# A change to a kernel

A Trainium2 kernel in raw Bass for eight cores. Each change is traced through the code before it is run; then its result is given, and at the end why.

## The inputs

From the reference program:

~~~python
kernel_name = 'mk_seq_preln_d1_jaxref_r8_7c46b5'
~~~

The reference program's inputs, by name, type and shape, before any split over the cores:

~~~text
L0_attn_x: float32 [1, 2048, 128]
L0_attn_Wq: float32 [128, 128]
L0_attn_Wkv: float32 [256, 128]
L0_attn_Wo: float32 [128, 128]
L0_ffn_w_gate: float32 [352, 128]
L0_ffn_w_up: float32 [352, 128]
L0_ffn_w_down: float32 [128, 352]
~~~

## The kernel

This version passes the check below. Parts that the changes do not touch are left out, as marked.

~~~python
from contextlib import ExitStack
import concourse.bass as bass
from concourse import mybir
F32 = mybir.dt.float32
BF16 = mybir.dt.bfloat16
I32 = mybir.dt.int32
U32 = mybir.dt.uint32
ALU = mybir.AluOpType
ACT = mybir.ActivationFunctionType
AX_X = mybir.AxisListType.X
P = 128
CORES = 8
N, D = 2048, 128
HEADS, DH = 16, 8
PAIRS = HEADS // 2
INNER = 352
BLOCK = 16
LN_EPS = 1e-5
DEN_EPS = 1e-8
MASKED = -3.0e38
CHUNK = 512
TILES = CHUNK // P
CHUNKS = N // CHUNK
KEY_TILES = N // P
OWN = N // CORES
SEGS = OWN // P
SUB = P // CORES
SUBS = OWN // SUB
GROUP = 2 * SUB
STRIP = GROUP * CORES
GROUPS = P // GROUP
QUAD = 4
QUADS = HEADS // QUAD
PARTS_MAX = 4
Q_PARTS = (0, 0, 1, 1, 0, 2)
K_PARTS = (0, 1, 0, 1, 2, 0)
PRODUCTS = len(Q_PARTS)
MAX_ROW = 2 * DH * PRODUCTS
ONES_BY_VEC = 3
BANKS = 7
ACC_BANK = BANKS
P_RING = 12
HALF = INNER // 2
EXPONENT = 0x7F800000
ROUND_BASE = 1.5 * 2.0 ** 22
TIE_DOWN = 1.0 - 2.0 ** -22
W_ROWS = 88
W_TILES = 2 * INNER // W_ROWS
W_JOBS = W_TILES // 2
Q_STEPS = 9
WARM_UP = 40
WARM_STEP = 3
DOWN_ROWS = HALF // 2
DOWN_TILES = INNER // DOWN_ROWS
RUNS = [((0,), 0), ((0,), 1), ((0, 1), 2), ((0, 1), 3), ((1,), 0), ((1,), 1)]
UNITS = [(s, g) for segs, g in RUNS for s in segs]
SETUPS = ("q", *range(CHUNKS))
SPLIT_ON_VEC = ("q", 0, 1)
POOL_STEPS = (6, 7, 8)
ACT_LOADS = (1,)
POOL_SPREADS = (("q", 1), (0, 2), (0, 5), (1, 1), (2, 1), (2, 2))
def block_no(b):
    return SETUPS.index(b)
def block_tiles(b):
    return SEGS if b == "q" else TILES
def quant_engine(job, i):
    return "pool" if i in POOL_STEPS and not (job[0] in "xh" and job[1] == SEGS - 1) else "vec"
def spread_queue(b, r):
    return "pool" if (b, r) in POOL_SPREADS else "sync"
def score_banks(s):
    whole = []
    for r in range(GROUPS):
        keys = STRIP * (GROUPS * s + r + 1)
        for n in range(keys // CHUNK):
            whole.append((r, n * CHUNK, CHUNK, (n + 1) * CHUNK == keys, n))
    whole.sort(key=lambda piece: piece[4])
    groups = [whole[i:i + 2] for i in range(0, len(whole), 2)]
    groups.append([(r, STRIP * (GROUPS * s + r), STRIP, True, PARTS_MAX - 1) for r in range(0, GROUPS, 2)])
    return sorted(groups, key=bank_chunk)
def banks_of(group):
    return sum(w for _, _, w, _, _ in group) // CHUNK
def bank_chunk(group):
    return max((k0 + w - 1) // CHUNK for _, k0, w, _, _ in group)
def prob_subs(run, kt):
    segs = RUNS[run][0]
    return range(max(segs[0] * SUBS // SEGS, kt), (segs[-1] + 1) * SUBS // SEGS)
def prob_width(run, kt):
    return SUB * len(prob_subs(run, kt))
def key_tiles(run):
    return (RUNS[run][0][-1] + 1) * KEY_TILES // SEGS
def on_diagonal(run, kt):
    return kt >= RUNS[run][0][0] * KEY_TILES // SEGS
def heads_at_once(run, kt):
    return QUAD if QUAD * prob_width(run, kt) <= CHUNK else QUAD // 2
def run_of(s, g):
    return next(i for i, (segs, quad) in enumerate(RUNS) if quad == g and s in segs)
ENGINES = ("pe", "act", "vec", "pool", "sp", "dma")
START = {"pe": 6.6, "act": 1.0, "vec": 4.3, "pool": 2.7, "sp": 0.7, "dma": 0.9}
ISSUE_EACH = 0.016
LATENCY = 0.2
SAME_ENGINE = 0.1
LOAD_LATENCY = 2.2
DMA_LATENCY = 1.3
DMA_US = 0.6
POOL_DMA_US = 0.8
ISSUE_US = 0.42
SPREAD_US = 0.55
LOAD_US = {"q": 0.6, "w": 1.2, "wf": 2.4}
CHUNK_LOAD_US = 1.25
SCORE_US = {1: 0.65, 2: 1.18}
QUANT_US = (0.33, 0.08, 0.12, 0.25, 0.16, 0.16, 0.25, 0.25, 0.25)
JOBS = [("w", r) for r in range(W_JOBS)] + [("wd", r) for r in range(2)]
JOBS += [(name, m, half) for name in "xh" for m in range(SEGS) for half in range(2)]
STAGES = {
    "load_w": (("act", ISSUE_US), ("dma", LOAD_US["w"])), "load_wf": (("sp", 2 * ISSUE_US), ("dma", LOAD_US["wf"])),
    "warm": (("pe", 0.165),), "qp_zero": (("pool", 1.85),), "ones": (("act", 5.6),),
    "counts": (("pool", 0.25),), "ln_rstd": (("pool", 1.2),),
    "proj_v": (("pe", 0.87), ("act", 0.5)), "part_1": (("act", 0.52),), "part_2": (("act", 0.52),),
    "max": (("vec", 0.1), ("pool", 0.9)), "max_T": (("pe", 0.25), ("act", 0.55)),
    "acc": (("act", 0.2),), "out_T": (("pe", 0.11), ("vec", 0.5)), "attn_T": (("pe", 0.11), ("act", 0.2)),
    "out_proj": (("pe", 0.22), ("vec", 0.2)), "f_stats": (("vec", 0.4),), "f_rstd": (("pool", 1.2),),
    "f_norm": (("vec", 0.26),), "f_T": (("pe", 0.11), ("act", 0.2)), "gate_up": (("pe", 0.6), ("act", 0.25), ("vec", 0.55)),
    "h_T": (("pe", 0.22), ("act", 0.28)), "down_0": (("pe", 0.43),), "down": (("pe", 0.43), ("vec", 0.2), ("sp", DMA_US)),
    "w_T": (("pe", 0.45), ("act", 0.4)), "wd_T": (("pe", 0.43), ("act", 0.5)),
}
SHARED_USERS = {"x_T", "proj", "proj_v", "max_T", "out_T", "attn_T", "out_proj", "f_T", "gate_up", "h_T", "down_0", "down",
                "w_T", "wd_T"}
NO_BANK = {"pv", "warm", "down"}
IN_ORDER = {"load", "counts", "ln_stats", "ln_rstd", "ln_norm", "proj", "rest_1", "part_2", "part_3", "max"}
BANK_SHARE = {"score": 2, "prob": 5}
BANK_SLACK = 0.3
def spreads(b, queue=None):
    which = Q_PARTS if b == "q" else K_PARTS
    return [(r, part) for r, part in enumerate(which) if queue in (None, spread_queue(b, r))]
def whole_in_bank(b):
    return b in SPLIT_ON_VEC[1:]
def stages(step):
    kind, *a = step
    if kind == "score":
        u, j = a
        group = score_banks(UNITS[u][0])[j]
        return ("pe", 0.215 * banks_of(group) + 0.107 * sum(diag for *_, diag, _ in group)), ("vec", SCORE_US[banks_of(group)])
    if kind == "pv":
        return ("pe", max(QUAD * prob_width(*a) / 2400, 4 * QUAD * ISSUE_EACH)),
    if kind == "prob":
        run, kt, _ = a
        heads, n = heads_at_once(run, kt), prob_width(run, kt)
        on_pe = ("pe", max(heads * n / 2400, 4 * heads * ISSUE_EACH))
        return (on_pe, ("act", 0.08 + heads * n / 1200)) + ((("pool", 0.25),) if on_diagonal(run, kt) else ())
    if kind == "quant":
        job, i = a
        by = quant_engine(job, i)
        width = {"x": 0.25, "h": 0.72, "w": 1.0, "wd": 0.72}[job[0]]
        return (by, (0.06 + QUANT_US[i] * width) * (1 if by == "vec" else 2.6)),
    if kind == "load":
        return ("act" if a[0] in ACT_LOADS else "sp", ISSUE_US), ("dma", LOAD_US.get(a[0], CHUNK_LOAD_US))
    if kind == "spread":
        return (("sp", DMA_US) if spread_queue(*a) == "sync" else ("pool", POOL_DMA_US)), ("dma", SPREAD_US)
    if kind in ("ln_stats", "ln_norm"):
        return ("vec", 0.12 + 0.28 * block_tiles(a[0]) if kind == "ln_stats" else 0.26 * block_tiles(a[0])),
    if kind == "x_T":
        return ("pe", 0.11 * block_tiles(a[0])), ("act", 0.05 + 0.11 * block_tiles(a[0]))
    if kind == "proj":
# ... lines 164 to 166 left out
    if kind in ("rest_1", "part_3"):
        return ("vec" if a[0] in SPLIT_ON_VEC else "pool", 0.6 if a[0] in SPLIT_ON_VEC else 1.25),
    return STAGES[kind]
def drained_by(step):
    if step[0] == "proj" and whole_in_bank(step[1]):
        return ("rest_1", step[1]), "vec"
    if step[0] in ("score", "out_T", "out_proj", "gate_up", "down") or step == ("proj", "q"):
        return step, "vec"
    return step, "act"
def needs(step, eng):
    kind, *a = step
    def after(*before, extra=0.0, by=None):
        return [(before, by or stages(before)[-1][0], extra)]
    if kind == "load" and a[0] in ACT_LOADS and eng == "act":
# ... lines 181 to 190 left out
    if kind == "proj" and a[0] == "q" and eng == "pe":
        return after("x_T", "q") + after("load_w", extra=LOAD_LATENCY)
    if kind == "counts" and a[0] == 0:
        return after("load_w", extra=LOAD_LATENCY)
    if kind == "spread" and eng != "dma":
        b, r = a
        part = (Q_PARTS if b == "q" else K_PARTS)[r]
        first = ("part_1" if b == "q" else "proj", b)
        part_there = [(first, "act", 0.0)] if part == 0 else after(("part_2", "part_3")[part - 1], b)
        return part_there + (after("qp_zero") if b == "q" else [])
    if kind == "score" and eng == "pe":
        blocks = ["q", bank_chunk(score_banks(UNITS[a[0]][0])[a[1]])]
        return after("ones") + [need for b in blocks for r, _ in spreads(b) for need in after("spread", b, r, extra=DMA_LATENCY)]
    if kind == "max" and eng == "vec":
        return [need for j in range(len(score_banks(UNITS[a[0]][0]))) for need in after("score", a[0], j)]
    if kind == "prob":
        segs, g = RUNS[a[0]]
        if eng == "pe":
            return [need for s in segs for need in after("max_T", UNITS.index((s, g)))]
        i = PROBS.index(tuple(a))
        return after("pv", *PROBS[i - P_RING][:2]) if eng == "act" and i >= P_RING else []
# ... lines 212 to 221 left out
        job, i = a
        if i > 0:
            return after("quant", job, i - 1, extra=SAME_ENGINE)
        if job[0] in "xh":
# ... lines 226 to 244 left out
    if kind in chain and eng == stages(step)[0][0]:
        return after(chain[kind], *a)
    return []
WARM_STEPS = [(where, i) for where, count in (("start", 64), ("x", 26), ("h", 26)) for i in range(count)]
PROBS = [(run, kt, h) for run in range(len(RUNS)) for kt in range(key_tiles(run))
         for h in range(0, QUAD, heads_at_once(run, kt))]
PRODUCTS_OF = list(dict.fromkeys(p[:2] for p in PROBS))
def all_steps():
    steps = [(kind, b) for kind in ("load", "ln_stats", "ln_rstd", "ln_norm", "x_T", "proj", "rest_1", "part_2", "part_3")
             for b in SETUPS]
    steps += [(kind, c) for kind in ("counts", "proj_v") for c in range(CHUNKS)]
    steps += [("warm", *w) for w in WARM_STEPS]
    steps += [("qp_zero",), ("ones",), ("load_w",), ("load_wf",), ("part_1", "q"), ("w_T", 0), ("w_T", 1), ("wd_T",)]
    steps += [("spread", b, r) for part in range(3) for b in SETUPS for r, p in spreads(b) if p == part]
    steps += [("score", u, j) for u, (s, _) in enumerate(UNITS) for j in range(len(score_banks(s)))]
    steps += [("prob", *p) for p in PROBS] + [("pv", *p) for p in PRODUCTS_OF]
    steps += [(kind, u) for kind in ("max", "max_T") for u in range(len(UNITS))]
    steps += [(kind, run) for kind in ("acc", "out_T") for run in range(len(RUNS))]
    steps += [("quant", job, i) for job in JOBS for i in range(Q_STEPS)]
    steps += [(kind, m) for kind in ("attn_T", "out_proj", "f_stats", "f_rstd", "f_norm", "f_T", "down_0", "down")
              for m in range(SEGS)]
    return steps + [(kind, m, half) for kind in ("gate_up", "h_T") for m in range(SEGS) for half in range(2)]
URGENT = -100.0
URGENT_PATIENCE = 0.6
PATIENCE = {"pe": 0.13, "act": 0.58, "vec": 0.03, "pool": 0.19, "sp": 0.07, "dma": 0.0}
RANK = {"score": -5.81, "max": -20.66, "ffn": 6.82, "weights": 41.99, "setup": (-15.0, -14.0, -13.0, -12.0, -11.0), "proj_v": 5.9,
        "pv_lag": -0.43}
def first_unit(run):
    segs, g = RUNS[run]
    return UNITS.index((segs[0], g))
def rank(step):
# ... lines 276 to 279 left out
    if kind in ("max", "max_T"):
        return a[0] + RANK["max"]
    if kind in ("prob", "pv"):
        return first_unit(a[0]) + len(RUNS[a[0]][0]) * a[1] / key_tiles(a[0]) - (RANK["pv_lag"] if kind == "pv" else 0)
    if kind in ("acc", "out_T"):
        return first_unit(a[0]) - 2.0
    if kind == "quant":
        job, i = a
        if job[0] in ("w", "wd"):
            return RANK["weights"] + 0.01 * JOBS.index(job)
        return RANK["ffn"] if job[1] < SEGS - 1 else URGENT + 0.1 * job[2]
    if kind in ("w_T", "wd_T", "load_wf"):
        return RANK["weights"]
    if step == ("f_norm", SEGS - 1):
        return URGENT - 1
    if kind in ("attn_T", "out_proj", "f_stats", "f_rstd", "f_norm", "f_T", "gate_up", "h_T", "down_0", "down"):
        return RANK["ffn"] if a[0] < SEGS - 1 else URGENT
    if kind == "warm":
        return 1000.0
    if kind in ("load_w", "qp_zero", "ones"):
        return RANK["setup"][0] - 1.0
    if kind in ("proj_v", "counts"):
        return RANK["setup"][block_no(a[0])] + RANK["proj_v"]
    return RANK["setup"][block_no(a[0])]
def banks_needed(step):
    return banks_of(score_banks(UNITS[step[1]][0])[step[2]]) if step[0] == "score" else 1
def find_banks(count, free_at):
    places = []
    for first in range(0, BANKS - count + 1, count):
# ... lines 309 to 316 left out
    at, (_, first) = min((p for p in places if p[0] <= soon + BANK_SLACK), key=lambda p: p[1]) if count == 1 else min(places)
    return at, first
def make_orders():
    steps = all_steps()
    tasks = [(step, eng) for step in steps for eng, _ in stages(step)]
    time_of = {(step, eng): us for step in steps for eng, us in stages(step)}
    before, followers = {}, {task: [] for task in tasks}
    for step in steps:
        engines = [eng for eng, _ in stages(step)]
        for i, eng in enumerate(engines):
# ... lines 327 to 331 left out
    for kind in IN_ORDER:
        fixed.append([s for s in steps if s[0] == kind])
# ... lines 334 to 339 left out
        for t, _ in need:
# ... lines 341 to 346 left out
    frees, bank_of, held_before, in_use = {}, {}, {}, dict.fromkeys(BANK_SHARE, 0)
    to_reduce = []
    def release(task):
        ready = max([ends[t] + extra for t, extra in before[task]], default=0.0)
        open_tasks[task[1]].append((ready, task[0]))
# ... lines 352 to 356 left out
        for eng in ENGINES:
# ... lines 358 to 376 left out
        start, eng, step = best
# ... lines 378 to 407 left out
def bass_preln_attention_fp4_ffn(nc, x_keys, x_own, w_attn, w_gate_up, w_down, out):
    orders, bank_of, held_before = make_orders()
    def numbers(eng, *kinds):
        return {s: i for i, s in enumerate(s for s in orders[eng] if s[0] in kinds)}
# ... lines 412 to 418 left out
    for eng in ("vec", "pool"):
# ... lines 420 to 422 left out
    for eng in ("act", "vec"):
        drains = [users_by_drain[s, eng] for s in orders[eng] if (s, eng) in users_by_drain]
        drain_no.update({s: (eng, i + 1) for i, s in enumerate(drains)})
    with ExitStack() as ctx:
        def sb(name, shape, dt):
            return ctx.enter_context(nc.sbuf_tensor(name, shape, dt))
        def sem(name):
            return ctx.enter_context(nc.semaphore(name))
        QP = sb("QP", [P, PAIRS, 2, OWN], BF16)
        KP = sb("KP", [P, PAIRS, N], BF16)
# ... lines 433 to 438 left out
        wd_in = sb("wd_in", [P, INNER], F32)
        wgu_T = sb("wgu_T", [P, 2 * INNER], F32)
        wd_T = sb("wd_T", [DOWN_ROWS, DOWN_TILES, P], F32)
        ident = sb("ident", [P, P], F32)
        ident_b = sb("ident_b", [P, P], BF16)
        strip_mask = sb("strip_mask", [P, STRIP], BF16)
        head_scale = sb("head_scale", [P, 2], F32)
        minus_half = sb("minus_half", [P, TILES], F32)
        blocks_n = len(SETUPS)
        stats = sb("stats", [P, blocks_n, TILES, 6], F32)
        mean_var = sb("mean_var", [P, blocks_n, TILES, 2], F32)
        var_eps = sb("var_eps", [P, blocks_n, TILES], F32)
        rstd = sb("rstd", [P, blocks_n, TILES], F32)
# ... lines 452 to 464 left out
        attn_T = sb("attn_T", [P, SEGS, P], F32)
        x1 = sb("x1", [P, SEGS, D], F32)
        f_stats = sb("f_stats", [P, SEGS, 6], F32)
        f_mean_var = sb("f_mean_var", [P, SEGS, 2], F32)
        f_var_eps = sb("f_var_eps", [P, SEGS], F32)
        f_rstd = sb("f_rstd", [P, SEGS], F32)
# ... lines 471 to 479 left out
        ps = ctx.enter_context(nc.psum_tensor("ps", [P, 8, CHUNK], F32))
# ... lines 481 to 485 left out
        consts_ready, idents_ready = sem("consts_ready"), sem("idents_ready")
        qp_cleared, maxima_cleared, acc_cleared = sem("qp_cleared"), sem("maxima_cleared"), sem("acc_cleared")
# ... lines 488 to 496 left out
        rest_done = {by: sem(f"rest_done_{by}") for by in ("vec", "pool")}
        part3_done = {by: sem(f"part3_done_{by}") for by in ("vec", "pool")}
        qk_spread = {b: sem(f"qk_spread_{b}") for b in SETUPS}
        qk_spread_2 = {b: sem(f"qk_spread_2_{b}") for b in SETUPS}
        score_filled, score_reduced = sem("score_filled"), sem("score_reduced")
# ... lines 502 to 507 left out
        quant_done = {"vec": sem("quant_done_vec"), "pool": sem("quant_done_pool")}
        tanh_done, silu_done = sem("tanh_done"), sem("silu_done")
        y_stored = sem("y_stored")
        def filled(step):
            return shared_no[step] + 1
        def wait_drained(eng, step):
            if step[0] == "score":
                eng.wait_ge(score_reduced, score_no[step] + 1)
            elif step[0] == "prob":
                eng.wait_ge(prob_done, prob_no[step] + 1)
            else:
                by, n = drain_no[step]
                eng.wait_ge(shared_drained[by], n)
        def wait_quant(eng, job, i=Q_STEPS - 1):
            by, n = step_done[job, i]
            eng.wait_ge(quant_done[by], n)
        def wait_spread(eng, b):
            eng.wait_ge(qk_spread[b], 16 * len(spreads(b, "sync")))
            if spreads(b, "pool"):
                eng.wait_ge(qk_spread_2[b], 16 * len(spreads(b, "pool")))
        def tiles_until(b):
            return sum(block_tiles(k) for k in SETUPS[:block_no(b) + 1])
        def blocks(ap):
            return ap.rearrange("p (b k) -> p b k", k=BLOCK)
# ... lines 532 to 544 left out
        def split_by(b):
            return "vec" if b in SPLIT_ON_VEC else "pool"
        def split_count(b):
            return sum(split_by(k) == split_by(b) for k in SETUPS[:block_no(b) + 1])
        def split(eng, unit, step):
            kind, b = step
            n, slot = block_no(b), block_no(b)
            if kind == "rest_1":
# ... lines 553 to 555 left out
                    unit.tensor_tensor(qk_rest[:, slot], ps[:, bank_of["proj", b]], parts[:, slot, 0],
                                       ALU.subtract).then_inc(shared_drained["vec"], 1)
                else:
                    wait_drained(eng, ("proj", b))
                    unit.tensor_tensor(whole, whole, parts[:, slot, 0], ALU.subtract).then_inc(rest_done[split_by(b)], 1)
            else:
                eng.wait_ge(part2_done, n + 1)
                unit.tensor_tensor(parts[:, slot, 2], qk_rest[:, slot], parts[:, slot, 1],
                                   ALU.subtract).then_inc(part3_done[split_by(b)], 1)
        def wait_rest(eng, b):
            if whole_in_bank(b):
                wait_drained(eng, ("proj", b))
            else:
                same = [k for k in SETUPS if split_by(k) == split_by(b) and not whole_in_bank(k)]
                eng.wait_ge(rest_done[split_by(b)], same.index(b) + 1)
        def wait_part(eng, b, part):
            if b == "q":
                eng.wait_ge(qp_cleared, 1)
            if part < 2:
                eng.wait_ge((part1_done, part2_done)[part], block_no(b) + 1)
            else:
                eng.wait_ge(part3_done[split_by(b)], split_count(b))
        def spread_to(b):
            if b == "q":
                return QP[:].rearrange("p a h i -> p a (h i)"), Q_PARTS
            return KP[:, :, b * CHUNK:(b + 1) * CHUNK], K_PARTS
        def quantise(eng, unit, job, i):
            data, a, m, (amax, scale, inv), rows, nb = quant_views(job)
            def per_block(ap):
                return ap.unsqueeze(2).broadcast_to([rows, nb, BLOCK])
            if i > 0:
                wait_quant(eng, job, i - 1)
            else:
# ... lines 589 to 592 left out
                else:
                    wait_drained(eng, ("gate_up", *job[1:]))
            if i == 0:
                ins = unit.tensor_reduce(amax, blocks(data), AX_X, ALU.max, apply_absolute_value=True)
# ... lines 597 to 611 left out
            else:
                ins = unit.tensor_tensor(blocks(data), blocks(a), per_block(scale), ALU.mult)
            ins.then_inc(quant_done[step_done[job, i][0]], 1)
        out_view = out.rearrange("(t p) d -> t p d", p=P)
        block = ctx.enter_context(nc.Block())
        @block.sync
        def _(sp):
            for step in orders["sp"]:
                kind, *a = step
                if kind == "load" and a[0] == "q":
                    sp.dma_start(x_q[:], x_own).then_inc(xq_loaded, 16)
                elif kind == "load":
                    c = a[0]
                    sp.dma_start(x_sb[:, c], x_keys[c]).then_inc(x_loaded[c], 16)
                elif kind == "load_wf":
                    sp.dma_start(wgu_in[:], w_gate_up).then_inc(wf_loaded, 16)
                    sp.dma_start(wd_in[:], w_down).then_inc(wf_loaded, 16)
                elif kind == "spread":
                    b, r = a
                    dst, which = spread_to(b)
                    wait_part(sp, b, which[r])
                    sp.dma_start(dst[r:MAX_ROW:PRODUCTS], parts[:, block_no(b), which[r]]).then_inc(qk_spread[b], 16)
                elif kind == "down":
                    m = a[0]
                    wait_drained(sp, step)
                    sp.dma_start(out_view[m], y_sb[:, m]).then_inc(y_stored, 16)
            sp.wait_ge(y_stored, 16 * SEGS)
        @block.gpsimd
        def _(pool):
            chain = [0]
            def link(ins):
                chain[0] += 1
                ins.then_inc(pool_chain, 1)
                return chain[0]
            nc.gpsimd.memset(minus_half[:], -0.5)
# ... lines 647 to 651 left out
            pool.wait_ge(pool_chain, a)
            nc.gpsimd.tensor_copy(ident_b[:], ident[:]).then_inc(idents_ready, 1)
            pool.wait_ge(pool_chain, b)
            nc.gpsimd.affine_select(out=strip_mask[:], in_=strip_mask[:], compare_op=ALU.is_ge, fill=MASKED,
                                    base=CORES - 1, pattern=[[-1, STRIP]], channel_multiplier=CORES).then_inc(consts_ready, 1)
            for step in orders["pool"]:
                kind, *a = step
# ... lines 659 to 716 left out
        def _(act):
            for step in orders["act"]:
# ... lines 719 to 737 left out
                elif kind == "acc":
# ... lines 739 to 741 left out
                    if run > 0:
                        act.wait_ge(shared_filled, filled(("out_T", run - 1)))
                    nc.scalar.copy(acc_sb[:, 0:segs].rearrange("p s i -> p (s i)"),
                                   ps[:, ACC_BANK, 0:segs * P]).then_inc(acc_drained, 1)
                elif kind == "part_1":
                    wait_drained(act, ("proj", "q"))
                    nc.scalar.copy(parts[:, 0, 0], qk_rest[:, 0]).then_inc(part1_done, 1)
                elif kind == "part_2":
                    b = a[0]
                    wait_rest(act, b)
                    nc.scalar.copy(parts[:, block_no(b), 1], qk_rest[:, block_no(b)]).then_inc(part2_done, 1)
                elif kind == "proj":
                    b = a[0]
                    n, slot = block_no(b), block_no(b)
                    bank = bank_of[step]
                    act.wait_ge(shared_filled, filled(step))
                    nc.scalar.copy(parts[:, slot, 0], ps[:, bank]).then_inc(part1_done, 1)
                    if not whole_in_bank(b):
                        nc.scalar.copy(qk_rest[:, slot], ps[:, bank]).then_inc(shared_drained["act"], 1)
                elif kind == "gate_up":
                    m, half = a
                    bank = bank_of[step]
                    act.wait_ge(shared_filled, filled(step))
                    nc.scalar.activation(th[:, m, half * HALF:(half + 1) * HALF], ps[:, bank, 0:HALF], ACT.Tanh,
                                         scale=0.5).then_inc(tanh_done, 1)
                elif kind in ("x_T", "proj_v", "max_T", "attn_T", "f_T", "h_T", "w_T", "wd_T"):
                    bank = bank_of[step]
                    src = ps[:, bank, :]
                    act.wait_ge(shared_filled, filled(step))
                    if kind == "x_T":
                        n, w = block_no(a[0]), block_tiles(a[0]) * P
                        last = nc.scalar.copy(xn_T[:, n, 0:w], src[:, 0:w])
                    elif kind == "proj_v":
                        c = a[0]
                        heads = src.rearrange("p (t h d) -> p t h d", t=TILES, d=DH)
                        first = c * TILES
                        if c == 0:
                            act.wait_ge(w_loaded, 16)
# ... lines 780 to 796 left out
                    else:
                        dst = hq_T[:, a[0], 2 * a[1]:2 * a[1] + 2] if kind == "h_T" else wd_T[:]
                        tiles = 2 if kind == "h_T" else DOWN_TILES
                        last = nc.scalar.copy(dst, ps[0:DOWN_ROWS, bank, 0:tiles * P].rearrange("p (j i) -> p j i", i=P))
                    last.then_inc(shared_drained["act"], 1)
        @block.vector
        def _(vec):
            nc.vector.memset(ps[:, ACC_BANK, 0:OWN], 0.0).then_inc(acc_cleared, 1)
            half_rows = P // 2
            for head in range(2):
                for col in range(2):
                    nc.vector.memset(head_scale[head * half_rows:(head + 1) * half_rows, col:col + 1],
                                     DH ** -0.5 if head == col else 0.0).then_inc(scale_set, 1)
            for pairs in (slice(0, 1), slice(1, ONES_BY_VEC)):
                nc.vector.memset(KP[MAX_ROW:P, pairs].bitcast(U32), 0x3F803F80).then_inc(ones_set, 1)
            nc.vector.memset(part_max[:], MASKED).then_inc(maxima_cleared, 1)
            for step in orders["vec"]:
                kind, *a = step
                if kind == "score":
                    u, j = a
                    i = score_no[step]
                    group = score_banks(UNITS[u][0])[j]
                    w, first = group[0][2], bank_of[step]
                    maxima = part_max[:, u].rearrange("p r n -> p (r n)")
                    slots = [r * PARTS_MAX + n for r, _, _, _, n in group]
                    vec.wait_ge(score_filled, i + 1)
                    if i == 0:
                        vec.wait_ge(maxima_cleared, 1)
                    pieces = ps[:, first:first + banks_of(group)].rearrange("p b (a w) -> p (b a) w", w=w)
                    ins = nc.vector.tensor_reduce(maxima[:, slots[0]:slots[-1] + 1:slots[1] - slots[0]], pieces, AX_X, ALU.max)
                    ins.then_inc(score_reduced, 1)
                elif kind == "max":
                    u = a[0]
                    vec.wait_ge(score_reduced, last_score[u])
                    nc.vector.tensor_reduce(neg_max[:, u], part_max[:, u], AX_X, ALU.max, negate=True).then_inc(neg_max_done, 1)
                elif kind == "ln_stats":
                    b = a[0]
# ... lines 834 to 839 left out
                    for t in range(block_tiles(b)):
                        nc.vector.bn_stats(stats[:, n, t], tokens[:, t]).then_inc(stats_done, 1)
                    vec.wait_ge(stats_done, until)
                    for t in range(block_tiles(b)):
                        nc.vector.bn_aggr(mean_var[:, n, t], stats[:, n, t]).then_inc(means_done, 1)
                elif kind == "ln_norm":
                    b = a[0]
# ... lines 847 to 862 left out
                elif kind == "out_T":
# ... lines 864 to 867 left out
                    heads = ps[:, bank, 0:n * P].rearrange("p (s h r) -> p s h r", s=n, h=QUAD)
                    nc.vector.tensor_scalar(den[:, run, 0:n], heads[:, :, :, DH], DEN_EPS, None, ALU.add).then_inc(den_done, 1)
                    vec.wait_ge(den_done, run + 1)
                    nc.vector.reciprocal(rden[:, run, 0:n], den[:, run, 0:n]).then_inc(rden_done, 1)
                    vec.wait_ge(rden_done, run + 1)
                    for i, s in enumerate(segs):
                        ins = nc.vector.tensor_tensor(
                            attn[:, s, g * QUAD * DH:(g + 1) * QUAD * DH].rearrange("p (h d) -> p h d", d=DH),
                            heads[:, i, :, 0:DH], rden[:, run, i].unsqueeze(2).broadcast_to([P, QUAD, DH]), ALU.mult)
                    ins.then_inc(shared_drained["vec"], 1)
                elif kind == "out_proj":
                    m = a[0]
                    bank = bank_of[step]
                    vec.wait_ge(shared_filled, filled(step))
                    nc.vector.tensor_tensor(x1[:, m], ps[:, bank, 0:D], x_q[:, m], ALU.add).then_inc(shared_drained["vec"], 1)
                elif kind == "f_stats":
                    m = a[0]
                    wait_drained(vec, ("out_proj", m))
                    nc.vector.bn_stats(f_stats[:, m], x1[:, m]).then_inc(f_stats_done, 1)
                    vec.wait_ge(f_stats_done, m + 1)
                    nc.vector.bn_aggr(f_mean_var[:, m], f_stats[:, m]).then_inc(f_means_done, 1)
                elif kind == "f_norm":
                    m = a[0]
# ... lines 891 to 895 left out
                elif kind == "gate_up":
# ... lines 897 to 900 left out
                    nc.vector.scalar_tensor_tensor(out=th[:, m, cols], in0=th[:, m, cols], scalar=1.0,
                                                   in1=ps[:, bank, 0:HALF], op0=ALU.add, op1=ALU.mult).then_inc(silu_done, 1)
                    vec.wait_ge(silu_done, silu_no[step] + 1)
                    nc.vector.scalar_tensor_tensor(out=hg[:, m, cols], in0=th[:, m, cols], scalar=0.5,
                                                   in1=ps[:, bank, HALF:INNER], op0=ALU.mult,
                                                   op1=ALU.mult).then_inc(shared_drained["vec"], 1)
                elif kind == "down":
                    m = a[0]
                    bank = bank_of[step]
                    vec.wait_ge(shared_filled, filled(step))
                    nc.vector.tensor_tensor(y_sb[:, m], ps[:, bank, 0:D], x1[:, m], ALU.add).then_inc(shared_drained["vec"], 1)
        @block.tensor
        def _(pe):
            def take(step):
                for user in held_before.get(step, ()):
                    wait_drained(pe, user)
                return bank_of[step]
            pe.wait_ge(idents_ready, 1)
            def idle(products):
                for _ in range(products):
                    pe.matmul(ps[:, ACC_BANK, OWN:OWN + P], ident_b[:], ident_b[:], start=True, stop=True, skip_group_check=True)
# ... lines 922 to 924 left out
            for step in orders["pe"]:
                kind, *a = step
                if kind == "score":
                    u, j = a
                    s, g = UNITS[u]
                    i = score_no[step]
                    banks = score_banks(s)[j]
                    if i == 0:
                        wait_spread(pe, "q")
                        pe.wait_ge(qp_cleared, 1)
                        pe.wait_ge(consts_ready, 1)
                        pe.wait_ge(ones_set, 2)
                        pe.wait_ge(ones_copied, 1)
                    for c in range(bank_chunk(banks) + 1):
                        if c not in chunks_seen:
                            chunks_seen.add(c)
                            wait_spread(pe, c)
                    first, at = take(step), 0
                    for r, k0, w, diagonal, _ in banks:
                        slot, col = first + at // CHUNK, at % CHUNK
                        at += w
                        sub = 2 * (GROUPS * s + r)
                        for h in range(QUAD):
                            k, head = divmod(h, 2)
                            mm = pe.matmul(ps[GROUP * h:GROUP * (h + 1), slot, col:col + w], QP[:, 2 * g + k, head, sub * SUB:(sub + 2) * SUB],
                                           KP[:, 2 * g + k, k0:k0 + w], start=(col == 0), stop=True, skip_group_check=True)
                        col += w
                        if diagonal:
                            for h in range(QUAD):
                                mm = pe.matmul(ps[GROUP * h:GROUP * (h + 1), slot, col - STRIP:col], ident_b[:, 0:GROUP],
                                               strip_mask[:], start=False, stop=True, skip_group_check=True)
                    mm.then_inc(score_filled, 1)
                elif kind == "prob":
                    run, kt, first = a
                    segs, g = RUNS[run]
                    subs, heads, w = prob_subs(run, kt), heads_at_once(run, kt), 2 * prob_width(run, kt)
                    if (kt, first) == (0, 0):
                        for s in segs:
                            wait_drained(pe, ("max_T", UNITS.index((s, g))))
                    tile = ps[:, take(step), 0:heads * w // 2]
                    for k in range(heads // 2):
                        pair = 2 * g + first // 2 + k
                        for c in range(0, P, GROUP):
                            mm = pe.matmul(tile[c:c + GROUP, k * w:(k + 1) * w], KP[:, pair, kt * P + c:kt * P + c + GROUP],
                                           QP[:, pair, :, subs.start * SUB:subs.stop * SUB],
                                           start=(k == 0), stop=True, skip_group_check=True)
                    mm.then_inc(prob_filled, 1)
                elif kind == "pv":
                    run, kt = a
# ... lines 974 to 976 left out
                    if kt // TILES not in values_seen:
                        values_seen.add(kt // TILES)
                        wait_drained(pe, ("proj_v", kt // TILES))
                        pe.wait_ge(v_counted, kt // TILES + 1)
                    if kt == 0:
# ... lines 982 to 985 left out
                    for h in range(QUAD):
# ... lines 987 to 993 left out
                        mm = pe.matmul(ps[rows:rows + DH + 1, ACC_BANK, end - n:end], V1[:, kt, g * QUAD + h, :],
                                       probs[:, i % P_RING, h % heads * n:(h % heads + 1) * n], start=(kt == 0),
                                       stop=(kt == key_tiles(run) - 1), skip_group_check=True)
                    mm.then_inc(pv_done, 1)
                elif kind == "warm":
                    if a[0] != "start" or not values_seen:
                        idle(WARM_STEP)
                elif kind in SHARED_USERS:
                    b = take(step)
                    bank = ps[:, b]
                    if kind == "x_T":
                        for t in range(block_tiles(a[0])):
                            pe.wait_ge(xn_done, tiles_until(a[0]) - block_tiles(a[0]) + t + 1)
                            mm = pe.transpose(bank[:, t * P:(t + 1) * P], xn[:, block_no(a[0]), t], ident[:])
                    elif kind == "proj":
                        n, w = block_no(a[0]), block_tiles(a[0]) * P
                        wait_drained(pe, ("x_T", a[0]))
                        if a[0] == "q":
                            pe.wait_ge(w_loaded, 16)
# ... lines 1013 to 1027 left out
                    elif kind == "attn_T":
                        for g in range(QUADS):
                            wait_drained(pe, ("out_T", run_of(a[0], g)))
                        mm = pe.transpose(bank[:, 0:P], attn[:, a[0]], ident[:])
                    elif kind == "out_proj":
                        wait_drained(pe, ("attn_T", a[0]))
                        mm = pe.matmul(bank[:, 0:D], attn_T[:, a[0]], wo, start=True, stop=True)
                    elif kind == "f_T":
# ... lines 1036 to 1038 left out
                    elif kind == "gate_up":
                        m, half = a
                        wait_drained(pe, ("f_T", m))
                        if (m, half) == (0, 0):
                            wait_drained(pe, ("w_T", 0))
                            wait_drained(pe, ("w_T", 1))
                        for k in range(2):
                            w0 = k * INNER + half * HALF
# ... lines 1047 to 1054 left out
                    elif kind in ("down_0", "down"):
                        m, half = a[0], int(kind == "down")
                        wait_drained(pe, ("h_T", m, half))
                        if kind == "down_0" and m == 0:
                            wait_drained(pe, ("wd_T",))
                        for j in range(2 * half, 2 * half + 2):
                            mm = pe.matmul(bank[:, 0:D], hq_T[:, m, j], wd_T[:, j], start=(j == 0), stop=(j == DOWN_TILES - 1))
# ... lines 1062 to 1068 left out
                    else:
                        for r in range(2):
                            wait_quant(pe, ("wd", r))
                        for j in range(DOWN_TILES):
                            mm = pe.transpose(ps[0:DOWN_ROWS, b, j * P:(j + 1) * P],
                                              wd_in[:, j * DOWN_ROWS:(j + 1) * DOWN_ROWS], ident[:])
                    mm.then_inc(shared_filled, 1)
def kernel(L0_attn_x, L0_attn_Wq, L0_attn_Wkv, L0_attn_Wo, L0_ffn_w_gate, L0_ffn_w_up, L0_ffn_w_down):
    import numpy as np
# ... lines 1078 to 1080 left out
    def by_input(w):
        return np.ascontiguousarray(np.asarray(w).T)
    def pairs_last(w):
        return np.ascontiguousarray(np.asarray(w).reshape(PAIRS, 2, DH, D).transpose(3, 1, 2, 0).reshape(D, D))
    def by_partition(tiles):
        return np.ascontiguousarray(np.swapaxes(tiles, -3, -2))
# ... lines 1087 to 1090 left out
    for core in range(CORES):
# ... lines 1092 to 1101 left out
    args = [nc.dram_tensor(n, a.shape, mb.dt.from_np(a.dtype), kind="ExternalInput").ap() for n, a in in_maps[0].items()]
    out = nc.dram_tensor("out", (OWN, D), mb.dt.float32, kind="ExternalOutput").ap()
# ... lines 1104 to 1107 left out
~~~

## The check

Each version is built for the chip and then run in the instruction-level simulator with its race detector on. The run must end, and the outputs must be finite and agree with the reference within bounds. A version can fail by a data race, a semaphore race, a deadlock, NaN or inf, wrong values, a read of memory that it has not written, or a refusal by the build. The simulator fills memory that was never written with NaN and refuses most reads of bytes that still belong to an earlier tile. The race detector takes semaphore waits and drains, with what follows from them, as order. Queue order serves between TensorE's matmuls and transposes, except in the row-tile case below; on another engine it does not order a compute instruction's write after an earlier compute instruction's read, whatever the distance. It also counts as data races, when nothing orders them, two engines on one PSUM bank and 32-partition quadrant, reads included; two matmuls from different row tiles of one tiling mode into one bank and quadrant; and two Pool instructions in which different Q7 cores both read or both write the same 16 partitions, the cores being counted from each operand's start partition. A wait on an engine's compute instruction covers its earlier compute instructions. Most reads of SBUF or PSUM bytes last written under another tensor's name are refused, padding included.

## Change 1, to the kernel above

~~~diff
--- before.py
+++ after.py
@@ -40,6 +40,7 @@
 BANKS = 7
 ACC_BANK = BANKS
 P_RING = 12
+MASKED_RING = 6
 HALF = INNER // 2
 EXPONENT = 0x7F800000
 ROUND_BASE = 1.5 * 2.0 ** 22
@@ -56,7 +57,7 @@
 UNITS = [(s, g) for segs, g in RUNS for s in segs]
 SETUPS = ("q", *range(CHUNKS))
 SPLIT_ON_VEC = ("q", 0, 1)
-POOL_STEPS = (6, 7, 8)
+POOL_JOBS = {"w": (6, 7, 8), "wd": (6, 7, 8), "x": (6, 7, 8), "h": (6, 7, 8)}
 ACT_LOADS = (1,)
 POOL_SPREADS = (("q", 1), (0, 2), (0, 5), (1, 1), (2, 1), (2, 2))
 def block_no(b):
@@ -64,7 +65,7 @@
 def block_tiles(b):
     return SEGS if b == "q" else TILES
 def quant_engine(job, i):
-    return "pool" if i in POOL_STEPS and not (job[0] in "xh" and job[1] == SEGS - 1) else "vec"
+    return "pool" if i in POOL_JOBS[job[0]] and not (job[0] in "xh" and job[1] == SEGS - 1) else "vec"
 def spread_queue(b, r):
     return "pool" if (b, r) in POOL_SPREADS else "sync"
 def score_banks(s):
@@ -74,7 +75,9 @@
         for n in range(keys // CHUNK):
             whole.append((r, n * CHUNK, CHUNK, (n + 1) * CHUNK == keys, n))
     whole.sort(key=lambda piece: piece[4])
-    groups = [whole[i:i + 2] for i in range(0, len(whole), 2)]
+    groups = [[piece] for piece in whole if piece[3]]
+    whole = [piece for piece in whole if not piece[3]]
+    groups += [whole[i:i + 2] for i in range(0, len(whole), 2)]
     groups.append([(r, STRIP * (GROUPS * s + r), STRIP, True, PARTS_MAX - 1) for r in range(0, GROUPS, 2)])
     return sorted(groups, key=bank_chunk)
 def banks_of(group):
@@ -107,8 +110,12 @@
 SPREAD_US = 0.55
 LOAD_US = {"q": 0.6, "w": 1.2, "wf": 2.4}
 CHUNK_LOAD_US = 1.25
-SCORE_US = {1: 0.65, 2: 1.18}
-QUANT_US = (0.33, 0.08, 0.12, 0.25, 0.16, 0.16, 0.25, 0.25, 0.25)
+PAIR_US = 1.18
+MASKED_US = {CHUNK: 0.70, STRIP: 0.44}
+QUANT_US = {"x": (0.18, 0.15, 0.15, 0.18, 0.16, 0.16, 0.18, 0.18, 0.18),
+            "h": (0.29, 0.15, 0.16, 0.30, 0.21, 0.21, 0.29, 0.29, 0.29),
+            "wd": (0.29, 0.15, 0.16, 0.30, 0.21, 0.21, 0.29, 0.29, 0.29),
+            "w": (0.37, 0.14, 0.19, 0.38, 0.25, 0.25, 0.37, 0.37, 0.37)}
 JOBS = [("w", r) for r in range(W_JOBS)] + [("wd", r) for r in range(2)]
 JOBS += [(name, m, half) for name in "xh" for m in range(SEGS) for half in range(2)]
 STAGES = {
@@ -117,13 +124,13 @@
     "counts": (("pool", 0.25),), "ln_rstd": (("pool", 1.2),),
     "proj_v": (("pe", 0.87), ("act", 0.5)), "part_1": (("act", 0.52),), "part_2": (("act", 0.52),),
     "max": (("vec", 0.1), ("pool", 0.9)), "max_T": (("pe", 0.25), ("act", 0.55)),
-    "acc": (("act", 0.2),), "out_T": (("pe", 0.11), ("vec", 0.5)), "attn_T": (("pe", 0.11), ("act", 0.2)),
-    "out_proj": (("pe", 0.22), ("vec", 0.2)), "f_stats": (("vec", 0.4),), "f_rstd": (("pool", 1.2),),
-    "f_norm": (("vec", 0.26),), "f_T": (("pe", 0.11), ("act", 0.2)), "gate_up": (("pe", 0.6), ("act", 0.25), ("vec", 0.55)),
-    "h_T": (("pe", 0.22), ("act", 0.28)), "down_0": (("pe", 0.43),), "down": (("pe", 0.43), ("vec", 0.2), ("sp", DMA_US)),
-    "w_T": (("pe", 0.45), ("act", 0.4)), "wd_T": (("pe", 0.43), ("act", 0.5)),
+    "acc": (("act", 0.27),), "out_T": (("pe", 0.15), ("vec", 0.62)), "attn_T": (("pe", 0.15), ("act", 0.27)),
+    "out_proj": (("pe", 0.3), ("vec", 0.28)), "f_stats": (("vec", 0.5),), "f_rstd": (("pool", 1.2),),
+    "f_norm": (("vec", 0.26),), "f_T": (("pe", 0.15), ("act", 0.27)), "gate_up": (("pe", 0.7), ("act", 0.32), ("vec", 0.68)),
+    "h_T": (("pe", 0.22), ("act", 0.37)), "down_0": (("pe", 0.35),), "down": (("pe", 0.35), ("vec", 0.29), ("sp", DMA_US)),
+    "mask": (("pe", 0.11), ("act", 0.3)), "w_T": (("pe", 0.45), ("act", 0.4)), "wd_T": (("pe", 0.43), ("act", 0.5)),
 }
-SHARED_USERS = {"x_T", "proj", "proj_v", "max_T", "out_T", "attn_T", "out_proj", "f_T", "gate_up", "h_T", "down_0", "down",
+SHARED_USERS = {"mask", "x_T", "proj", "proj_v", "max_T", "out_T", "attn_T", "out_proj", "f_T", "gate_up", "h_T", "down_0", "down",
                 "w_T", "wd_T"}
 NO_BANK = {"pv", "warm", "down"}
 IN_ORDER = {"load", "counts", "ln_stats", "ln_rstd", "ln_norm", "proj", "rest_1", "part_2", "part_3", "max"}
@@ -139,7 +146,7 @@
     if kind == "score":
         u, j = a
         group = score_banks(UNITS[u][0])[j]
-        return ("pe", 0.215 * banks_of(group) + 0.107 * sum(diag for *_, diag, _ in group)), ("vec", SCORE_US[banks_of(group)])
+        return ("pe", 0.215 * banks_of(group)), ("vec", sum(MASKED_US[w] for _, _, w, diag, _ in group if diag) or PAIR_US)
     if kind == "pv":
         return ("pe", max(QUAD * prob_width(*a) / 2400, 4 * QUAD * ISSUE_EACH)),
     if kind == "prob":
@@ -150,8 +157,7 @@
     if kind == "quant":
         job, i = a
         by = quant_engine(job, i)
-        width = {"x": 0.25, "h": 0.72, "w": 1.0, "wd": 0.72}[job[0]]
-        return (by, (0.06 + QUANT_US[i] * width) * (1 if by == "vec" else 2.6)),
+        return (by, QUANT_US[job[0]][i] * (1 if by == "vec" else 1.9)),
     if kind == "load":
         return ("act" if a[0] in ACT_LOADS else "sp", ISSUE_US), ("dma", LOAD_US.get(a[0], CHUNK_LOAD_US))
     if kind == "spread":
@@ -198,6 +204,8 @@
         first = ("part_1" if b == "q" else "proj", b)
         part_there = [(first, "act", 0.0)] if part == 0 else after(("part_2", "part_3")[part - 1], b)
         return part_there + (after("qp_zero") if b == "q" else [])
+    if kind == "score" and eng == "vec" and any(diag for *_, diag, _ in score_banks(UNITS[a[0]][0])[a[1]]):
+        return after("mask")
     if kind == "score" and eng == "pe":
         blocks = ["q", bank_chunk(score_banks(UNITS[a[0]][0])[a[1]])]
         return after("ones") + [need for b in blocks for r, _ in spreads(b) for need in after("spread", b, r, extra=DMA_LATENCY)]
@@ -254,7 +262,7 @@
              for b in SETUPS]
     steps += [(kind, c) for kind in ("counts", "proj_v") for c in range(CHUNKS)]
     steps += [("warm", *w) for w in WARM_STEPS]
-    steps += [("qp_zero",), ("ones",), ("load_w",), ("load_wf",), ("part_1", "q"), ("w_T", 0), ("w_T", 1), ("wd_T",)]
+    steps += [("mask",), ("qp_zero",), ("ones",), ("load_w",), ("load_wf",), ("part_1", "q"), ("w_T", 0), ("w_T", 1), ("wd_T",)]
     steps += [("spread", b, r) for part in range(3) for b in SETUPS for r, p in spreads(b) if p == part]
     steps += [("score", u, j) for u, (s, _) in enumerate(UNITS) for j in range(len(score_banks(s)))]
     steps += [("prob", *p) for p in PROBS] + [("pv", *p) for p in PRODUCTS_OF]
@@ -296,7 +304,7 @@
         return RANK["ffn"] if a[0] < SEGS - 1 else URGENT
     if kind == "warm":
         return 1000.0
-    if kind in ("load_w", "qp_zero", "ones"):
+    if kind in ("load_w", "qp_zero", "ones", "mask"):
         return RANK["setup"][0] - 1.0
     if kind in ("proj_v", "counts"):
         return RANK["setup"][block_no(a[0])] + RANK["proj_v"]
@@ -442,6 +450,8 @@
         ident = sb("ident", [P, P], F32)
         ident_b = sb("ident_b", [P, P], BF16)
         strip_mask = sb("strip_mask", [P, STRIP], BF16)
+        query_mask = sb("query_mask", [P, CHUNK], F32)
+        masked = sb("masked", [P, MASKED_RING, CHUNK], BF16)
         head_scale = sb("head_scale", [P, 2], F32)
         minus_half = sb("minus_half", [P, TILES], F32)
         blocks_n = len(SETUPS)
@@ -764,11 +774,13 @@
                     act.wait_ge(shared_filled, filled(step))
                     nc.scalar.activation(th[:, m, half * HALF:(half + 1) * HALF], ps[:, bank, 0:HALF], ACT.Tanh,
                                          scale=0.5).then_inc(tanh_done, 1)
-                elif kind in ("x_T", "proj_v", "max_T", "attn_T", "f_T", "h_T", "w_T", "wd_T"):
+                elif kind in ("mask", "x_T", "proj_v", "max_T", "attn_T", "f_T", "h_T", "w_T", "wd_T"):
                     bank = bank_of[step]
                     src = ps[:, bank, :]
                     act.wait_ge(shared_filled, filled(step))
-                    if kind == "x_T":
+                    if kind == "mask":
+                        last = nc.scalar.copy(query_mask[:, CHUNK - STRIP:CHUNK], src[:, 0:STRIP])
+                    elif kind == "x_T":
                         n, w = block_no(a[0]), block_tiles(a[0]) * P
                         last = nc.scalar.copy(xn_T[:, n, 0:w], src[:, 0:w])
                     elif kind == "proj_v":
@@ -810,20 +822,34 @@
             for pairs in (slice(0, 1), slice(1, ONES_BY_VEC)):
                 nc.vector.memset(KP[MAX_ROW:P, pairs].bitcast(U32), 0x3F803F80).then_inc(ones_set, 1)
             nc.vector.memset(part_max[:], MASKED).then_inc(maxima_cleared, 1)
+            nc.vector.memset(query_mask[:, 0:CHUNK - STRIP], 0.0).then_inc(maxima_cleared, 1)
+            masked_by = []
             for step in orders["vec"]:
                 kind, *a = step
                 if kind == "score":
                     u, j = a
                     i = score_no[step]
                     group = score_banks(UNITS[u][0])[j]
-                    w, first = group[0][2], bank_of[step]
+                    first, count = bank_of[step], len(group)
                     maxima = part_max[:, u].rearrange("p r n -> p (r n)")
                     slots = [r * PARTS_MAX + n for r, _, _, _, n in group]
                     vec.wait_ge(score_filled, i + 1)
                     if i == 0:
-                        vec.wait_ge(maxima_cleared, 1)
-                    pieces = ps[:, first:first + banks_of(group)].rearrange("p b (a w) -> p (b a) w", w=w)
-                    ins = nc.vector.tensor_reduce(maxima[:, slots[0]:slots[-1] + 1:slots[1] - slots[0]], pieces, AX_X, ALU.max)
+                        vec.wait_ge(maxima_cleared, 2)
+                    if not group[0][3]:
+                        ins = nc.vector.tensor_reduce(maxima[:, slots[0]:slots[-1] + 1:slots[1] - slots[0]],
+                                                      ps[:, first:first + count], AX_X, ALU.max)
+                    else:
+                        if not masked_by:
+                            wait_drained(vec, ("mask",))
+                        for k, (_, _, w, _, _) in enumerate(group):
+                            if len(masked_by) >= MASKED_RING:
+                                vec.wait_ge(score_reduced, masked_by[-MASKED_RING] + 1)
+                            masked_by.append(i)
+                            ins = nc.vector.tensor_tensor_reduce(
+                                out=masked[:, len(masked_by) % MASKED_RING, 0:w], in0=ps[:, first, k * w:(k + 1) * w],
+                                in1=query_mask[:, CHUNK - w:CHUNK], scale=1.0, scalar=MASKED, op0=ALU.add, op1=ALU.max,
+                                accum_out=maxima[:, slots[k]:slots[k] + 1])
                     ins.then_inc(score_reduced, 1)
                 elif kind == "max":
                     u = a[0]
@@ -932,7 +958,6 @@
                     if i == 0:
                         wait_spread(pe, "q")
                         pe.wait_ge(qp_cleared, 1)
-                        pe.wait_ge(consts_ready, 1)
                         pe.wait_ge(ones_set, 2)
                         pe.wait_ge(ones_copied, 1)
                     for c in range(bank_chunk(banks) + 1):
@@ -940,7 +965,7 @@
                             chunks_seen.add(c)
                             wait_spread(pe, c)
                     first, at = take(step), 0
-                    for r, k0, w, diagonal, _ in banks:
+                    for r, k0, w, _, _ in banks:
                         slot, col = first + at // CHUNK, at % CHUNK
                         at += w
                         sub = 2 * (GROUPS * s + r)
@@ -948,11 +973,6 @@
                             k, head = divmod(h, 2)
                             mm = pe.matmul(ps[GROUP * h:GROUP * (h + 1), slot, col:col + w], QP[:, 2 * g + k, head, sub * SUB:(sub + 2) * SUB],
                                            KP[:, 2 * g + k, k0:k0 + w], start=(col == 0), stop=True, skip_group_check=True)
-                        col += w
-                        if diagonal:
-                            for h in range(QUAD):
-                                mm = pe.matmul(ps[GROUP * h:GROUP * (h + 1), slot, col - STRIP:col], ident_b[:, 0:GROUP],
-                                               strip_mask[:], start=False, stop=True, skip_group_check=True)
                     mm.then_inc(score_filled, 1)
                 elif kind == "prob":
                     run, kt, first = a
@@ -1001,7 +1021,12 @@
                 elif kind in SHARED_USERS:
                     b = take(step)
                     bank = ps[:, b]
-                    if kind == "x_T":
+                    if kind == "mask":
+                        pe.wait_ge(consts_ready, 1)
+                        for c in range(0, P, GROUP):
+                            mm = pe.matmul(ps[c:c + GROUP, b, 0:STRIP], ident_b[:, 0:GROUP], strip_mask[:],
+                                           start=True, stop=True, skip_group_check=True)
+                    elif kind == "x_T":
                         for t in range(block_tiles(a[0])):
                             pe.wait_ge(xn_done, tiles_until(a[0]) - block_tiles(a[0]) + t + 1)
                             mm = pe.transpose(bank[:, t * P:(t + 1) * P], xn[:, block_no(a[0]), t], ident[:])
~~~

### Trace

1. The hunks, in order.
- `MASKED_RING = 6` is new.
- `POOL_JOBS` replaces `POOL_STEPS`, and `quant_engine` follows it.
- `score_banks` puts each diagonal whole piece in a group of its own.
- Cost tables change, and `stages` with them.
- A step `("mask",)` joins `STAGES`, `SHARED_USERS`, `all_steps` and `rank`; `needs` places masked vec score stages after it.
- SBUF gains `query_mask` [128, 512] F32 and `masked` [128, 6, 512] BF16.
- ScalarE copies a mask bank into `query_mask[:, 256:512]`.
- VectorE clears `query_mask[:, 0:256]`, with a second increment of `maxima_cleared`.
- The vec score branch uses `tensor_tensor_reduce` on diagonal groups.
- TensorE loses the per-score mask matmuls and the `consts_ready` wait, and gains the mask step.

2. `POOL_JOBS`: all four job names, "w", "wd", "x" and "h", map to (6, 7, 8), so the assignment of quantise steps is the old one. The cost tables only alter what `make_orders` returns, the orders and the banks. `make_orders` and `find_banks` are partly left out; the printed waits come from the resulting orders through `held_before`, `drain_no` and the step numbers.

3. `score_banks(0)`: GROUPS = 4, STRIP = 256. Keys are 256, 512, 768 and 1024. Whole pieces are (1, n0, diagonal), (2, n0), (3, n0) and (3, n1, diagonal). The groups become [r1 n0], [r3 n1], [r2 n0, r3 n0] and the strips [r0, r2].
   `score_banks(1)`: keys are 1280, 1536, 1792 and 2048. Diagonals are r1 n2 and r3 n3. The others number 2 + 2 + 3 + 3 = 10, an even count.
   Does a single unmasked piece ever meet `slots[1]`? No: 2 and 10 both split into pairs, sorted by n as (r0, r1), (r2, r3), (r0, r1), (r2, r3), (r2, r3), and (r2, r3) for s = 0. The slot step is 4, giving exactly two outputs.

4. Strip slots are r·4 + 3 for r = 0 and 2. Whole pieces of r0 reach n1 and of r2 reach n2, so nothing shares slot 3 there. r3 n3 uses slot 15, and r3 has no strip piece. Every slot has at most one score writer per unit.

5. PSUM contents. Whole pieces start at col 0 with `start=True`. The strip group fills one bank: r0 at columns 0:256 with start, then r2 at 256:512 with `start=False`. By the Trainium skill's PSUM page, the first matmul clears written bits over the bank in each quadrant it writes, so the second overwrites. The four heads go to four quadrants, so each is cleared once. Removing `col += w` changes no later expression, since `col` is recomputed from `at`. `banks_of` gives 512/512 = 1 for a diagonal group or the strips and 2 for a pair, matching `first:first + count` in the pair branch and `ps[:, first, ...]` in the other.

6. Is the mask the same as before? The mask matmul uses `ident_b[:, 0:GROUP]` against `strip_mask[:]`, so each 32-partition quadrant receives mask rows 0..31, exactly what the removed matmul added. Off-diagonal products are 0 × finite, since -3.0e38 fits in BF16. A 512 piece is masked in columns 256:512, as the old `col - STRIP:col`; `query_mask[:, 0:512]` has zeros in the first half. A strip uses `query_mask[:, 256:512]`. The added values agree.

7. First writers of `query_mask`. The memset covers 0:256, the ScalarE copy 256:512; the bytes are disjoint. The vec reads follow `vec.wait_ge(maxima_cleared, 2)` at i = 0 and, at the first masked piece, `wait_drained(vec, ("mask",))`. `drained_by(("mask",))` falls to its last line, act; the copy ends with `last.then_inc(shared_drained["act"], 1)`. Both `maxima_cleared` increments come from VectorE itself, and the wait needs both. No half is read before it is written.

8. Mask bank. `take(step)` waits for the bank's earlier holders, `consts_ready` guards `strip_mask`, and `idents_ready` guards `ident_b`. The last of the four matmuls increments `shared_filled`; matmuls complete in order, so ScalarE reads a full 0:256. TensorE has no other printed reader of `strip_mask`, so the dropped `consts_ready` wait loses nothing. The other score waits (`qp_cleared`, `ones_set`, `ones_copied`, spreads) remain.

9. Could the new step deadlock? The printed Pool prologue raises `consts_ready` before the step loop, with waits on `pool_chain` only; lines 647 to 651 are left out. The order builder receives the vec dependence through `after("mask")`. PE mask, then act mask, then vec score is one direction. No cycle appears in the printed lines.

10. The ring. Let L be the list length before the append. The slot written is (L + 1) mod 6. Its previous user had length L - 5 after its own append, hence index L - 6, which is `masked_by[-6]`. First trips: L = 0..5 use slots 1, 2, 3, 4, 5, 0 with no wait. L = 6 uses slot 1 and waits for the score at index 0, plus 1. Can the wait name the current score? A group adds at most two pieces, so the entry six back is older. The increment sits on the group's last instruction, and a wait covers the engine's earlier ones. The overwrite is ordered for a middle or last trip as well.

11. Release of a score bank. A two-strip group makes two vec reads, with `score_reduced` on the second. TensorE's reuse goes through `wait_drained` on that score, so both reads are finished. The `max` step still waits on `last_score[u]`, which covers every accumulator write of the unit.

12. Legality of `tensor_tensor_reduce`. in0 is PSUM F32 and in1 SBUF F32: one PSUM tensor input, as the skill's PSUM page requires. All operands start at partition 0. The output is BF16 in SBUF, which is allowed; the accumulator goes to `part_max`, whose declaration is left out but which the code memsets and max-reduces already. Is BF16 in `out` a low-precision accumulation? The reduction is a max, and `out` is scratch nobody reads. Score + -3.0e38 stays finite in both formats. Whether the builder takes these keyword names is not visible here.

13. Space grows by 2048 + 6144 = 8192 bytes per partition. Several declarations are left out, so no total is formed.

14. Weighing. No fault was found. The riskiest new access is the reuse of `masked` slots, closed by `vec.wait_ge(score_reduced, masked_by[-MASKED_RING] + 1)`; the next is the read of `query_mask`, closed by `wait_drained(vec, ("mask",))`. The remaining doubt is the builder's treatment of the new instruction, the unseen scheduler and the space. The forecast is that the version passes.

Verdict before the run: it passes the check (chance of passing: 80 in 100).

### Result

The version passed the check.

## Why change 1 passed

A near version failed with a data race:

~~~text
RaceCondition: Single-core race (core 0)
WRITE(masked) without proper synchronization with prior op WRITE(masked) which is DVE instruction #85, but this WRITE is only synchronized with DVE instructions through #81.
Prior Instruction I-996 : DVE TENSOR_TENSOR_REDUCE_ADD_MAX wait:S[score_filled]>=3 out=[dt.float32@masked_set:[[1024, 128], [1, 512]], dt.float32@part_max_set+13:[[128, 128], [1, 1]]] in=[dt.float32@ps_set+1536:[[4096, 128], [1, 512]], dt.float32@query_mask_set:[[512, 128], [1, 512]], -300000000000000000000000000000000000000, 1] isa_opcode=174 verify=True op_name=TENSOR_TENSOR_REDUCE_ADD_MAX rd1_en=True subdim=0 shape=CustomDveShape.TTSS imm2=0.0 row=1 perf_max=0 stateful=False 
[cut]
~~~

From that version to this one:

~~~diff
--- before.py
+++ after.py
@@ -41,4 +41,5 @@
 ACC_BANK = BANKS
 P_RING = 12
+MASKED_RING = 6
 HALF = INNER // 2
 EXPONENT = 0x7F800000
@@ -451,5 +452,5 @@
         strip_mask = sb("strip_mask", [P, STRIP], BF16)
         query_mask = sb("query_mask", [P, CHUNK], F32)
-        masked = sb("masked", [P, 2, CHUNK], F32)
+        masked = sb("masked", [P, MASKED_RING, CHUNK], BF16)
         head_scale = sb("head_scale", [P, 2], F32)
         minus_half = sb("minus_half", [P, TILES], F32)
@@ -823,5 +824,5 @@
             nc.vector.memset(part_max[:], MASKED).then_inc(maxima_cleared, 1)
             nc.vector.memset(query_mask[:, 0:CHUNK - STRIP], 0.0).then_inc(maxima_cleared, 1)
-            masks_seen = 0
+            masked_by = []
             for step in orders["vec"]:
                 kind, *a = step
@@ -840,10 +841,12 @@
                                                       ps[:, first:first + count], AX_X, ALU.max)
                     else:
-                        if masks_seen == 0:
+                        if not masked_by:
                             wait_drained(vec, ("mask",))
                         for k, (_, _, w, _, _) in enumerate(group):
-                            masks_seen += 1
+                            if len(masked_by) >= MASKED_RING:
+                                vec.wait_ge(score_reduced, masked_by[-MASKED_RING] + 1)
+                            masked_by.append(i)
                             ins = nc.vector.tensor_tensor_reduce(
-                                out=masked[:, masks_seen % 2, 0:w], in0=ps[:, first, k * w:(k + 1) * w],
+                                out=masked[:, len(masked_by) % MASKED_RING, 0:w], in0=ps[:, first, k * w:(k + 1) * w],
                                 in1=query_mask[:, CHUNK - w:CHUNK], scale=1.0, scalar=MASKED, op0=ALU.add, op1=ALU.max,
                                 accum_out=maxima[:, slots[k]:slots[k] + 1])
~~~

The place most likely to break is the reuse of the scratch `masked`. Every masked reduction writes a full result there that nobody reads, so two writes of one slot meet with no data dependence between them. The check grants queue order between TensorE's matmuls and transposes, except in the row-tile case; the message above shows that on VectorE it did not order this later write after the earlier one, so a wait or an explicit drain that covers the earlier one is needed.

The line that supplies it is `vec.wait_ge(score_reduced, masked_by[-MASKED_RING] + 1)`. With six slots, the write to slot (L + 1) mod 6 follows the user recorded at index L − 6, and the wait is for that user's score. `score_reduced` rises on the last instruction of each group, and a wait covers the engine's earlier ones.

The near version had `masked_set` with `[[1024, 128], [1, 512]]`, a write of 512 elements in a row of 1024, that is one of two slots, picked by `masks_seen % 2`, and no wait in the loop over the group's pieces. Its message names a WRITE of `masked` against DVE instruction #85, a `TENSOR_TENSOR_REDUCE_ADD_MAX` into that buffer, while VectorE was synchronized only through #81. The lines that differ are the ring, its dtype and the wait. The dtype has no part in the ordering. A ring of six without the wait, or two slots with it, is not run.

The trace in hindsight. Step 10 decided it: the slot, the list index and the waited score recount correctly. 

Step 9 rested partly on the left-out lines 647 to 651 and the scheduler; step 12 left the builder's acceptance of `tensor_tensor_reduce` open, and step 13 the space total. The pass settles these for the build and the simulator: the instruction is accepted, the space suffices and no deadlock occurs. A run on a chip is not run.

To carry over. When a raw kernel adds a scratch output on VectorE that is never read, check each reuse of a slot for a semaphore wait that covers the slot's previous writer, and recount the ring index against the entry waited for.
